# A change to a kernel

A Trainium2 kernel in raw Bass. Each change is traced through the code before it is run; then its result is given, and at the end why.

## The inputs

The reference program's inputs, by name, type and shape:

~~~text
x: float32 [16, 128, 1024]
ctx_4096: float32 [16, 128, 1024]
g_xattn: float32 [1]
g_ffn: float32 [1]
L0_xattn_weight: float32 [128, 128, 3]
L0_ffn_gate_w: float32 [1024, 8]
L0_ffn_up_w: float32 [1024, 2048]
L0_ffn_down_w: float32 [2048, 1024]
L0_ffn_fc1_w: float32 [1024, 512]
L0_ffn_fc2_w: float32 [512, 1024]
L0_ffn_expert_w: float32 [512, 512]
L0_ffn_ln_gamma: float32 [1024]
L0_ffn_ln_beta: float32 [1024]
~~~

## The kernel

This version passes the check below. Parts that the changes do not touch are left out, as marked.

~~~python
from contextlib import ExitStack
import concourse.bass as bass
from concourse import mybir
ALU = mybir.AluOpType
ACT = mybir.ActivationFunctionType
AX = mybir.AxisListType
F32 = mybir.dt.float32
F16 = mybir.dt.float16
BF16 = mybir.dt.bfloat16
I32 = mybir.dt.int32
RMAX = bass.bass_isa.ReduceOp.max
RADD = bass.bass_isa.ReduceOp.add
P = 128
LN_EPS = 1e-5
COS_EPS = 1e-8
LOG_ACT = 10
LOG_W = 14
LAT_SHIFT = -15
HID_SHIFT = -45
WX, WG, WF1, WUP, W2E, WDN = range(6)
LO, HI = 0, 1
def flamingo_block(nc, x, ctx, g_xattn, g_ffn, w_xattn, w_gate, w_up, w_down, w_fc1, w_fc2,
                   w_expert, ln_gamma, ln_beta, out):
    B, C, T = x.shape
    INT = w_up.shape[1]
    LAT = w_fc1.shape[1]
    NE = w_gate.shape[1]
    KB = T // P
    IT = INT // P
    LT = LAT // P
    BB = 4
# ... lines 32 to 34 left out
    HALF = T // 2
    G = 3
    NR = 4
    CH = T // 32
    UIN = 16 * G * G
    with ExitStack() as es:
        def sb(name, shape, dt):
            return es.enter_context(nc.sbuf_tensor(name, shape, dt))
        def ps(name, shape):
            return es.enter_context(nc.psum_tensor(name, shape, F32))
        def sem(name):
            return es.enter_context(nc.semaphore(name))
        pair_dram = nc.dram_tensor("pair_scratch", (UT, P, 2 * KB * P), F16, kind="Internal").ap()
        side_dram = nc.dram_tensor("side_scratch", (B * T + 2,), F32, kind="Internal").ap()
        self_dram = nc.dram_tensor("self_scratch", (B * T,), F32, kind="Internal").ap()
        big = sb("big", [P, IT * T], F32)
        up_raw = big[:, :].rearrange("p (k i) -> p k i", k=KB)
        dn = big[:, :].bitcast(F16).rearrange("p (c s h) -> p c s h", c=IT, s=2)
        fc2_raw = big[:, 0:LT * T].rearrange("p (m h) -> p m h", m=LT)
        fc1_raw = big[:, (KB - 2) * INT:].rearrange("p (k l) -> p k l", k=KB)
        w2_raw = sb("w2", [P, LT, T], F32)
        w2 = w2_raw[:, :, :].bitcast(F16).rearrange("p l (s h) -> p l s h", s=2)
        gate = sb("gate", [P, KB, 2 * NE], F16)
        wx = sb("wx", [P, G, 2, P], F16)
        xT_f = sb("xT", [P, KB * TOK], F32)
        xT = xT_f[:, :].bitcast(F16).rearrange("p (k s t) -> p k s t", k=KB, s=2)
        fc1_staging = xT_f[:, :].bitcast(F16).rearrange("p (b s k i) -> p b s k i", b=LT, s=2, k=KB)
        ctx_first = xT_f[:, :].rearrange("p (j t) -> p j t", j=BB)
# ... lines 63 to 66 left out
        staging = hid[:, half_hid:].bitcast(F16).rearrange("p (b s k i) -> p b s k i", b=NR, s=2, k=KB)
# ... lines 68 to 73 left out
        ring = ring_f[:, :, :].bitcast(F16).rearrange("p r (s k i) -> p r s k i", s=2, k=KB)
        wx_raw = ring_f[:, 3, 0:G * P]
        gate_raw = ring_f[:, 3, G * P:G * P + KB * NE].rearrange("p (k e) -> p k e", k=KB)
        home = sb("home", [P, BB, T], F32)
        fc1_junk = home[:, 0:2, :].bitcast(BF16).rearrange("p b (k l) -> p (b k) l", l=LAT)
        ET = home[:, 2:4, :].rearrange("p a (b l) -> p (a b) l", b=2)
# ... lines 80 to 93 left out
        U = [ring_f[:, 0:G, :].bitcast(F16).rearrange("p g (s t) -> p g s t", s=2),
             lgb[:, 0:G * T].bitcast(F16).rearrange("p (g s t) -> p g s t", g=G, s=2)]
        sim_side = [side_a[:, :], spare[4]]
        sim_self = [ring_f[:, 3, :], bet]
        x_buf = [work[:, 0, :], work[:, 1, :], x_tail[:, 0, :], x_tail[:, 1, :]]
        prod_first = [w2_raw[:, 2, :], w2_raw[:, 3, :]]
# ... lines 100 to 110 stand in the diff
        fro = sb("fro", [P, LT + IT], F32)
        amr = sb("amr", [P, 8], F32)
        wexp = sb("wexp", [P, 8], I32)
        wsc = sb("wsc", [P, 8], F32)
        wp = sb("wp", [P, 8], F32)
        coef = sb("coef", [P, 8], F32)
        c_x, c_s, c_r = (coef[:, k:k + 1] for k in range(3))
# ... lines 118 to 126 left out
        lg = sb("lg", [P, BB, NE], F32)
# ... lines 128 to 132 left out
        psP = ps("psP", [P, G, HALF])
        psM = ps("psM", [P, 512])
        up_bank = [psS[:, 0:512], psS[:, 512:1024], psR[:, 0:512], psR[:, 512:1024]]
        const_rdy = sem("const_rdy")
        small_in = sem("small_in")
        g_in = sem("g_in")
        e_in, f2_in, f1_in, gb_in = sem("e_in"), sem("f2_in"), sem("f1_in"), sem("gb_in")
        upraw_in = [sem(f"upraw_in{k}") for k in range(KB)]
# ... lines 141 to 150 left out
        simrow_out, edge_out = sem("simrow_out"), sem("edge_out")
        out_done = sem("out_done")
        tanh_rdy = sem("tanh_rdy")
        amax_rdy, amax_all = sem("amax_rdy"), sem("amax_all")
        scale_rdy = sem("scale_rdy")
        gb_rdy = sem("gb_rdy")
        wxT_done, wx_hi, wx_rdy = sem("wxT_done"), sem("wx_hi"), sem("wx_rdy")
        gate_hi, gate_w_rdy = sem("gate_hi"), sem("gate_w_rdy")
        eT_done, eT_rdy = sem("eT_done"), sem("eT_rdy")
# ... lines 160 to 164 left out
        dn_hi = sem("dn_hi")
        dn_rdy = [sem(f"dn_rdy{k}") for k in range(2)]
        prod1, prod0 = sem("prod1"), sem("prod0")
        prod_used = sem("prod_used")
# ... lines 169 to 174 stand in the diff
        f_hi, f_rdy = sem("f_hi"), sem("f_rdy")
        p_done, comb, left_sum = sem("p_done"), sem("comb"), sem("left_sum")
        xn_rdy, tr_done, xt_hi, xt_rdy = sem("xn_rdy"), sem("tr_done"), sem("xt_hi"), sem("xt_rdy")
        home_rdy = sem("home_rdy")
# ... lines 179 to 209 left out
        def _(sp):
# ... lines 211 to 215 left out
            def load_ctx(m, j):
                q = BB * m + j
                if j > 0:
                    sp.wait_ge(prod_used, 2 * q)
                sp.dma_start(scr[0], ctx[bass.ds(q, 1)].rearrange("o p t -> p (o t)"))\
                    .then_inc(ctx_in, 16)
            def store_sims(m):
                sp.wait_ge(simo_rdy, m + 1)
                first = BB * T * m
# ... lines 225 to 230 stand in the diff
                    for k in range(G):
                        p0 = (k - P * g) % G
                        c0 = (P * g + p0) // G
                        num = (P - p0 + G - 1) // G
                        sp.dma_start(U[j % 2][p0:p0 + G * (num - 1) + 1:G, g, :, :],
                                     fp[j][c0:c0 + num, :, k:k + T]).then_inc(u_in[j % 2], 16)
            def sims_into(q, b):
                side = side_dram[bass.ds(q * T + 1, T + 1)].rearrange("(a t) -> a t", a=1)
# ... lines 239 to 241 left out
            def phase_a_loads(m, j):
# ... lines 243 to 253 left out
                sp.wait_ge(simrow_out, rows)
# ... lines 255 to 262 left out
            def first_unfold(j):
# ... lines 264 to 267 left out
                if j == 1:
                    sp.wait_ge(eT_done, LT)
                unfold_into(j)
            def first_sims(j):
                b = j % 2
                sp.wait_ge(simrow_out, 32)
# ... lines 274 to 276 left out
                if j == 0:
                    sp.wait_ge(wxT_done, 1)
                    sp.wait_ge(gate_w_rdy, 1)
                sims_into(j, b)
            def up_half(n, phase_a, first=False):
                m = n + 1
                for t in range(UT):
                    if t == 0:
                        sp.wait_ge(p_done, 2 * BB * m)
                    if t == G:
# ... lines 287 to 307 left out
                if phase_a:
                    store_sims(m)
# ... lines 310 to 316 left out
            sp.dma_start(ctx_first[:, 0, :], ctx[0]).then_inc(ctx_first_in[0], 16)
# ... lines 318 to 321 left out
            for j in range(1, BB):
                sp.dma_start(ctx_first[:, j, :], ctx[j]).then_inc(ctx_first_in[j], 16)
            sp.dma_start(wx_raw, w_xattn.rearrange("o c k -> o (c k)")).then_inc(small_in, 16)
            sp.dma_start(gate_raw, w_gate.rearrange("(k p) e -> p k e", p=P)).then_inc(small_in, 16)
            sp.dma_start(e_raw, w_expert.rearrange("(l p) m -> p l m", p=P)).then_inc(e_in, 16)
            sp.dma_start(fc2_raw, w_fc2.rearrange("(m p) h -> p m h", p=P)).then_inc(f2_in, 16)
            sp.dma_start(fc1_raw, w_fc1.rearrange("(k p) l -> p k l", p=P)).then_inc(f1_in, 16)
            sp.wait_ge(const_rdy, 1)
# ... lines 330 to 336 stand in the diff
                first_unfold(j)
                first_sims(j)
            up_half(0, True, first=True)
            for j in range(BB):
# ... lines 341 to 355 left out
        def _(pool):
            def products(m, j):
                q = BB * m + j
                pool.wait_ge(ctx_in, 16 * (q - BB + 1))
                if j > 0:
                    pool.wait_ge(prod_used, 2 * q - 1)
# ... lines 362 to 365 left out
                pool.drain().then_inc(prod1, 1)
                pool.tensor_tensor(scr[0], scr[0], scr[0], ALU.mult).then_inc(prod0, 1)
            def pad(b):
                for c0, c1 in ((0, 1), (T + 1, T + 3), (2 * T + 3, 2 * T + 4)):
                    pool.tensor_tensor(fp_flat[b][:, c0:c1], zeros[:, 0:c1 - c0], zeros[:, 0:c1 - c0], ALU.add)
            def pads(m):
                pool.wait_ge(part_rdy, m + 1)
                pad(0)
                pool.drain().then_inc(pads_rdy, 1)
            def finish(n, j):
# ... lines 376 to 378 left out
                pool.tensor_tensor(y[:, :], y[:, :], home[:, j, :], ALU.add)
                pool.drain().then_inc(y_fin, 1)
            def keep(m, j):
                pool.wait_ge(rs_rdy[L1], BB * m + j + 1)
                pool.wait_ge(xn_rdy, BB * m + j + 1)
                pool.tensor_tensor(home[:, j, :], work[:, j % 2, :], bet, ALU.add).then_inc(home_rdy, 1)
            def dn_lo(c):
                pool.wait_ge(dn_hi, c + 1)
                pool.tensor_scalar(dn_raw(c), dn_raw(c), wsc[:, WDN:WDN + 1], 1.0, ALU.mult, ALU.mult)
# ... lines 388 to 392 left out
                    pool.wait_ge(w2_lo, l + 1)
                    pool.tensor_scalar(w2[:, l, HI, :], hi_tmp[:, l % 2, :], 1.0, 1.0, ALU.mult,
                                       ALU.mult).then_inc(w2_rdy, 1)
            pool.memset(zeros[:, :], 0.0)
# ... lines 397 to 408 stand in the diff
                pool.drain()
            for b in range(BB):
                pad(b)
            pool.drain().then_inc(pads_rdy, 1)
            pool.drain().then_inc(const_rdy, 1)
            for j in range(BB):
                pool.wait_ge(ctx_first_in[j], 16)
                if j >= 2:
                    pool.wait_ge(prod_used, 2 * (j - 2) + 1)
                c = ctx_first[:, j, :]
                pool.tensor_tensor(prod_first[j % 2][:, 0:T - 1], c[:, 0:T - 1], c[:, 1:T], ALU.mult)\
                    .then_inc(prod1, 1)
                if j == 2:
                    pool.wait_ge(amax_rdy, 1)
                    pool.partition_all_reduce(amr[:, WX:WG + 1], amx[:, WX:WG + 1], P, RMAX)\
                        .then_inc(amax_all, 1)
            pool.wait_ge(amax_rdy, 2)
            pool.partition_all_reduce(amr[:, WF1:WF1 + 1], amx[:, WF1:WF1 + 1], P, RADD).then_inc(amax_all, 1)
# ... lines 427 to 432 left out
            for j in range(BB):
                for h in range(2):
                    pool.wait_ge(comb, 2 * j + h + 1)
                    left, same = scr[j % 2][:, 0:HALF], sim_self[j % 2][:, HALF * h:HALF * h + HALF]
                    pool.tensor_tensor(left, left, same, ALU.add).then_inc(left_sum, 1)
# ... lines 438 to 440 left out
            pool.wait_ge(amax_rdy, 3)
            pool.partition_all_reduce(amr[:, W2E:W2E + 1], amx[:, W2E:W2E + 1], P, RADD).then_inc(amax_all, 1)
            def up_half(n, first=False):
                for j in range(BB):
                    if first and j == BB - 1:
                        pool.wait_ge(amax_rdy, 4)
                        pool.partition_all_reduce(amr[:, WDN:WDN + 1], amx[:, WDN:WDN + 1], P, RADD)\
                            .then_inc(amax_all, 1)
# ... lines 449 to 455 left out
                if first:
# ... lines 457 to 459 left out
                    pool.tensor_scalar(gam, gam, th[:, 1:2], 1.0, ALU.mult, ALU.mult)
                    pool.tensor_scalar(bet, bet, th[:, 1:2], 1.0, ALU.mult, ALU.mult)
                    pool.drain()
                    for k in range(BB):
                        pool.tensor_tensor(home[:, k, :], home[:, k, :], bet, ALU.add)
# ... lines 465 to 476 left out
        def _(act):
            def std(k, q):
                act.wait_ge(var_rdy[k], q + 1)
                act.activation(sd[:, k, 1:2], sd[:, k, 0:1], ACT.Sqrt).then_inc(std_rdy[k], 1)
            def norms(m):
                act.wait_ge(s0_rdy, m + 1)
                act.activation(nrm[:, 0:33], sums[:, 0:33], ACT.Sqrt).then_inc(nrm_rdy, 1)
            def f_pairs(m, j):
# ... lines 485 to 492 left out
                else:
                    act.wait_ge(part_rdy, m + 1)
# ... lines 495 to 497 left out
                act.activation(scr[b], x_buf[j] if first else work[:, j % 2, :], ACT.Identity,
                               bias=rs[:, LX, 1:2] if not first else rs_x[:, 1, j:j + 1],
                               scale=rs[:, LX, 0:1] if not first else rs_x[:, 0, j:j + 1])
                act.drain()
                act.activation(fp[j if first else 0][:, 0, 1:T + 1], scr[b], ACT.Copy).then_inc(f_hi, 1)
            def x1_normal(m, j):
# ... lines 504 to 506 left out
                act.activation(scr[j % 2 if first else 0], x_buf[j] if first else work[:, j % 2, :],
                               ACT.Identity, bias=rs[:, L1, 1:2], scale=rs[:, L1, 0:1]).then_inc(xn_rdy, 1)
            def xt_his(m, j, h):
                bank = psM[:, :] if isinstance(m, int) and m == 0 else psP[:, h, :]
                act.wait_ge(tr_done, 2 * (BB * m + j) + h + 1)
                act.activation(xT[:, 4 * h:4 * h + 4, 0, P * j:P * j + P],
                               bank.rearrange("p (k t) -> p k t", k=4), ACT.Copy).then_inc(xt_hi, 1)
            def finish(n, j):
# ... lines 515 to 517 left out
                act.activation(y[:, :], y[:, :], ACT.Identity, bias=rs[:, LY, 1:2],
                               scale=rs[:, LY, 0:1]).then_inc(y_nrm, 1)
# ... lines 520 to 522 left out
            def take_s(n, j, phase_a):
# ... lines 524 to 526 left out
                act.activation(y[:, :], psS[:, :], ACT.Copy, scale=c_s).then_inc(s_evac, 1)
            def up_half(n, phase_a, first=False):
                m = n + 1
                for t in range(UT):
# ... lines 531 to 542 left out
                    if t < LT:
                        act.activation(lat[:, t, 0, :], bank, ACT.Copy, scale=2.0 ** LAT_SHIFT)\
                            .then_inc(l_hi, 1)
                    else:
# ... lines 547 to 550 left out
                        act.activation(buf, bank, ACT.Relu, scale=2.0 ** HID_SHIFT).then_inc(relu_rdy, 1)
                        act.wait_ge(sq_hid, i + 1)
                        act.activation(hT[:, t - LT, 0, :], buf, ACT.Copy).then_inc(h_hi, 1)
                    if phase_a and t == SUMS_T + 1:
                        norms(m)
                    if phase_a and t == LNX_T:
                        std(LX, BB * m)
                    if first:
# ... lines 559 to 562 left out
                        for c in range(*DN_SQUARE.get(t, (0, 0))):
# ... lines 564 to 566 left out
                            act.activation(hi_tmp[:, 0, :].bitcast(BF16), dn_raw(c), ACT.Square,
                                           accum_out=fro[:, LT + c:LT + c + 1])
# ... lines 569 to 571 left out
            def w2_split_hi(l):
                act.wait_ge(scale_rdy, 4)
                if l >= 2:
                    act.wait_ge(w2_rdy, l - 1)
                act.activation(hi_tmp[:, l % 2, :], w2_raw[:, l, :], ACT.Copy, scale=wsc[:, W2E:W2E + 1])\
                    .then_inc(w2_hi, 1)
            def dn_split_hi(c):
                act.wait_ge(scale_rdy, 5)
                if c >= 2:
                    act.wait_ge(dn_rdy[c % 2], c // 2)
                act.activation(dn[:, c, HI, :], dn_raw(c), ACT.Copy, scale=wsc[:, WDN:WDN + 1])\
                    .then_inc(dn_hi, 1)
            def tile_hi(it):
                act.wait_ge(scale_rdy, 3)
                if it >= NR:
                    act.wait_ge(stg_out[it % NR], 16 * (it // NR))
                act.activation(staging[:, it % NR, 0, :, :], up_raw[:, :, P * it:P * it + P], ACT.Copy,
                               scale=wsc[:, WUP:WUP + 1]).then_inc(stg_hi, 1)
# ... lines 590 to 593 left out
            def down_half(n, phase_a, first=False):
# ... lines 595 to 614 left out
                else:
                    std(LY, B - 1)
                    act.wait_ge(rs_rdy[LY], B)
                    for h in range(2):
                        yh = y[:, HALF * h:HALF * h + HALF]
                        act.activation(yh, yh, ACT.Identity, bias=rs[:, LY, 1:2], scale=rs[:, LY, 0:1])\
# ... lines 621 to 627 left out
            def up_squares(k):
# ... lines 629 to 634 left out
                act.activation(squares[n % 2], up_raw[:, k, :], ACT.Square).then_inc(sq_rdy, 1)
            def w2_evac(l):
                act.wait_ge(w2_done, l + 1)
                if l == 2:
                    act.wait_ge(part_rdy, 1)
                act.activation(w2_raw[:, l, :], (psS if l % 2 == 0 else psR)[:, :], ACT.Copy)\
                    .then_inc(w2_out, 1)
            def w2_squares(l):
                act.drain()
                act.activation(squares[0][:, 0:T], w2_raw[:, l, :], ACT.Square, accum_out=fro[:, l:l + 1])
                act.drain().then_inc(w2_sq, 1)
            act.wait_ge(g_in, 32)
            act.activation(th[:, :], g_col[:, :], ACT.Tanh).then_inc(tanh_rdy, 1)
            for j in range(BB):
                act.wait_ge(prod1, j + 1)
                act.activation(ctx_first[:, j, :], ctx_first[:, j, :], ACT.Square).then_inc(prod0, 1)
                if j == 0:
# ... lines 652 to 676 stand in the diff
                act.activation(fc1_staging[:, t, 0], fc1_raw[:, :, P * t:P * t + P], ACT.Copy,
                               scale=wsc[:, WF1:WF1 + 1]).then_inc(fc1_hi, 1)
            for t in range(LT):
                act.wait_ge(fc1_rdy, t + 1)
                act.dma_start(pair_dram[t], fc1_staging[:, t].rearrange("p s k i -> p (s k i)"))\
# ... lines 682 to 721 left out
        def _(dve):
            def half_stats(k, src, h):
                dve.bn_stats(st[:, k, h, :], src[:, HALF * h:HALF * h + HALF])
            def stats(k, src, mvk, sdk, halves=(0, 1)):
                for h in halves:
                    half_stats(k, src, h)
# ... lines 728 to 730 left out
                dve.tensor_scalar(sdk[:, 0:1], mvk[:, 1:2], LN_EPS, None, ALU.add).then_inc(var_rdy[k], 1)
            def scale_bias(k, q, scale, mvk, sdk, rsk):
                dve.wait_ge(std_rdy[k], q + 1)
                dve.reciprocal(sdk[:, 2:3], sdk[:, 1:2])
# ... lines 735 to 737 left out
                dve.tensor_scalar(sdk[:, 3:4], sdk[:, 3:4], -0.5, 1.5, ALU.mult, ALU.add)
                dve.drain()
                dve.scalar_tensor_tensor(out=rsk[:, 0:1], in0=sdk[:, 2:3], scalar=scale,
# ... lines 741 to 745 left out
            def normalise(k, q, src, scale, halves=(0, 1)):
                stats(k, src, mv[:, k, :], sd[:, k, :], halves)
                scale_bias(k, q, scale, mv[:, k, :], sd[:, k, :], rs[:, k, :])
            def sum_products(m, j, which):
                first = isinstance(m, int) and m == 0
                q = BB * m + j
                if which == 1:
                    dve.wait_ge(prod1, q + 1)
                    if j == 0 and not (isinstance(m, int) and m <= 1):
                        dve.wait_ge(out_done, 16 * BB * (m - 1))
                    src = prod_first[j % 2] if first else sides_a[:, 0:T]
                else:
                    dve.wait_ge(prod0, q + 1)
                    src = ctx_first[:, j, :] if first else scr[0]
                dve.transpose(y[:, :], src).then_inc(prod_used, 1)
                dve.drain()
                dve.tensor_reduce(part[:, which, CH * j:CH * j + CH],
                                  y[:, :].rearrange("p (c a) -> p c a", a=32), AX.X, ALU.add)
                if which == 0 and j == BB - 1:
                    dve.drain().then_inc(part_rdy, 1)
                else:
                    dve.drain()
            def cosines(m):
                dve.wait_ge(sums_done, m + 1)
                dve.tensor_copy(sums[:, 0:65], psM[:, 0:65])
                dve.drain().then_inc(s0_rdy, 1)
                dve.wait_ge(nrm_rdy, m + 1)
                a, b, c = nrm[:, 0:33], nt[:, 0, 0:33], nt[:, 1, 0:33]
                dve.tensor_scalar(a, a, COS_EPS, None, ALU.max)
                dve.drain()
                dve.reciprocal(b, a)
                dve.drain()
                dve.tensor_tensor(c, sums[:, 0:33], b, ALU.mult)
                dve.drain()
                dve.tensor_tensor(a, a, c, ALU.add)
                dve.drain()
                dve.tensor_scalar(a, a, 0.5, COS_EPS, ALU.mult, ALU.max)
                dve.drain()
                dve.tensor_tensor(nt[:, 0, 0:32], nrm[:, 0:32], nrm[:, 1:33], ALU.mult)
                dve.tensor_tensor(nt[:, 1, 0:32], nrm[:, 0:32], nrm[:, 0:32], ALU.mult)
                dve.drain()
                dve.reciprocal(nt[:, :, 0:32], nt[:, :, 0:32])
                dve.drain()
                if not (isinstance(m, int) and m == 0):
# ... lines 790 to 795 stand in the diff
                f, pair = (scr[j % 2], fp[j]) if first else (scr[0], fp[0])
                dve.wait_ge(f_hi, BB * m + j + 1)
                dve.tensor_tensor(pair[:, 1, 1:T + 1], f, pair[:, 0, 1:T + 1], ALU.subtract)\
                    .then_inc(f_rdy, 1)
            def combine(m, j):
# ... lines 801 to 808 left out
                for h in range(2):
# ... lines 810 to 814 left out
                    dve.scalar_tensor_tensor(out=left, in0=psP[:, 0, :], scalar=c_x,
                                             in1=sim_side[b][:, t0:t0 + HALF], op0=ALU.mult, op1=ALU.mult)
                    dve.scalar_tensor_tensor(out=same, in0=psP[:, 1, :], scalar=c_x, in1=same,
                                             op0=ALU.mult, op1=ALU.mult)
                    dve.scalar_tensor_tensor(out=right, in0=psP[:, 2, :], scalar=c_x,
# ... lines 820 to 822 left out
                    if not first:
                        dve.tensor_tensor(left, left, same, ALU.add)
                    dve.tensor_tensor(xh, xh, right, ALU.add)
# ... lines 826 to 830 left out
                    dve.tensor_tensor(xh, xh, left, ALU.add)
                    dve.drain()
                    half_stats(L1, xr, h)
                normalise(L1, q, xr, 2.0 ** LOG_ACT, ())
            def x_stats(m, j):
                dve.wait_ge(x_in[j % 2], (2 * m + j // 2) * 16)
                normalise(LX, BB * m + j, work[:, j % 2, :], 2.0 ** LOG_ACT)
            def x_stats_first():
# ... lines 839 to 847 left out
                dve.tensor_scalar(v, mv_x[:, :, 1], LN_EPS, None, ALU.add)
                dve.drain().then_inc(var_rdy[LX], BB)
                dve.wait_ge(std_rdy[LX], BB)
                dve.reciprocal(r, s)
# ... lines 852 to 856 left out
                dve.tensor_scalar(c, c, -0.5, 1.5, ALU.mult, ALU.add)
                dve.drain()
                dve.scalar_tensor_tensor(out=rs_x[:, 0, :], in0=r, scalar=2.0 ** LOG_ACT, in1=c,
# ... lines 860 to 864 left out
            def xt_los(m, j, halves=(0, 1)):
                for h in halves:
                    bank = psM[:, :] if isinstance(m, int) and m == 0 else psP[:, h, :]
# ... lines 868 to 871 left out
            def pow2(lo, hi, src, mult, add):
                dve.tensor_scalar(src, src, 2.0 ** -80, None, ALU.max)
                dve.drain()
                dve.tensor_scalar(wexp[:, lo:hi], src.bitcast(I32), mult, add, ALU.mult, ALU.add)
                dve.drain()
                dve.tensor_scalar(wsc[:, lo:hi].bitcast(I32), wexp[:, lo:hi], -2.0 ** 23,
                                  (254 + LOG_W) * 2.0 ** 23, ALU.mult, ALU.add)
                dve.tensor_scalar(wp[:, lo:hi].bitcast(I32), wexp[:, lo:hi], 2.0 ** 23, None, ALU.mult)
                dve.drain()
            def take_r(n, j):
# ... lines 882 to 884 left out
                dve.scalar_tensor_tensor(out=y[:, :], in0=psR[:, :], scalar=rw[:, j:j + 1], in1=y[:, :],
                                         op0=ALU.mult, op1=ALU.add).then_inc(r_evac, 1)
# ... lines 887 to 889 left out
            def routing(n):
                dve.wait_ge(gate_done, n + 1)
                lgp = psM[:, 128:128 + BB * 2 * NE].rearrange("p (j s e) -> p j s e", j=BB, s=2)
                dve.tensor_copy(lg[:, :, :], lgp[:, :, 0, :])
                dve.drain()
                dve.tensor_tensor(lg[:, :, :], lg[:, :, :], lgp[:, :, 1, :], ALU.add)
# ... lines 896 to 899 left out
                dve.tensor_tensor(rw[:, :], top[:, :, 0], top[:, :, 1], ALU.add)
# ... lines 901 to 903 left out
            def w2_split_lo(l):
                dve.wait_ge(w2_hi, l + 1)
                dve.scalar_tensor_tensor(out=w2[:, l, LO, :], in0=w2_raw[:, l, :], scalar=wsc[:, W2E:W2E + 1],
                                         in1=hi_tmp[:, l % 2, :], op0=ALU.mult, op1=ALU.subtract)\
                    .then_inc(w2_lo, 1)
            def dn_lo(c):
                dve.wait_ge(dn_hi, c + 1)
                dve.scalar_tensor_tensor(out=dn[:, c, LO, :], in0=dn_raw(c), scalar=wsc[:, WDN:WDN + 1],
                                         in1=dn[:, c, HI, :], op0=ALU.mult, op1=ALU.subtract)\
                    .then_inc(dn_rdy[0], 1)
            def tile_lo(it):
                dve.wait_ge(stg_hi, it + 1)
                dve.scalar_tensor_tensor(out=staging[:, it % NR, 1, :, :], in0=up_raw[:, :, P * it:P * it + P],
                                         scalar=wsc[:, WUP:WUP + 1], in1=staging[:, it % NR, 0, :, :],
                                         op0=ALU.mult, op1=ALU.subtract).then_inc(stg_rdy, 1)
            def norm_sum(k, c0, c1):
                dve.tensor_reduce(amx[:, k:k + 1], fro[:, c0:c1], AX.X, ALU.add)
                dve.drain().then_inc(amax_rdy, 1)
            def norm_scale(k, turn):
                dve.wait_ge(amax_all, turn)
                pow2(k, k + 1, amr[:, k:k + 1], 2.0 ** -24, 63.5)
            def up_half(n, phase_a, first=False):
                m = n + 1
                for t in range(UT):
                    bank = up_bank[t % NR]
# ... lines 929 to 943 left out
                    for j in range(BB if phase_a else 0):
                        if t in (sim_tile(first, j), sim_tile(first, j) + 1):
                            sum_products(m, j, 1 if t == sim_tile(first, j) else 0)
# ... lines 947 to 950 left out
                    if phase_a and t == SUMS_T + 1:
                        cosines(m)
# ... lines 953 to 957 left out
                    if first and t == SCALE_T:
                        norm_scale(WDN, 4)
                        dve.tensor_scalar(coef[:, 4:5], wp[:, WUP:WUP + 1], wp[:, WUP:WUP + 1],
                                          wp[:, WDN:WDN + 1], ALU.mult, ALU.mult)
                        dve.drain()
                        dve.tensor_scalar(c_s, coef[:, 4:5], 2.0 ** -17, None, ALU.mult)
                        dve.drain().then_inc(scale_rdy, 1)
# ... lines 965 to 971 left out
            def down_half(n, phase_a, first=False):
                m = n + 1
                for j in range(BB):
                    if phase_a:
                        f_los(m, j)
# ... lines 977 to 994 left out
            def last_rows():
                j = BB - 1
                dve.wait_ge(s_evac, B)
                for h in range(2):
                    yh = y[:, HALF * h:HALF * h + HALF]
                    dve.wait_ge(r_half, h + 1)
                    dve.scalar_tensor_tensor(out=yh, in0=psR[:, HALF * h:HALF * h + HALF],
                                             scalar=rw[:, j:j + 1], in1=yh, op0=ALU.mult, op1=ALU.add)
# ... lines 1003 to 1005 left out
                for h in range(2):
                    cols = slice(HALF * h, HALF * h + HALF)
                    dve.wait_ge(nrm_half, h + 1)
                    dve.tensor_tensor(y[:, cols], y[:, cols], gam[:, cols], ALU.mult)
                    dve.drain()
# ... lines 1011 to 1032 stand in the diff
                                     op1=ALU.subtract).then_inc(wx_rdy, 1)
            dve.wait_ge(gate_hi, 1)
# ... lines 1035 to 1041 stand in the diff
            for t in range(LT):
                dve.wait_ge(fc1_hi, t + 1)
                dve.scalar_tensor_tensor(out=fc1_staging[:, t, 1], in0=fc1_raw[:, :, P * t:P * t + P],
                                         scalar=wsc[:, WF1:WF1 + 1], in1=fc1_staging[:, t, 0],
                                         op0=ALU.mult, op1=ALU.subtract).then_inc(fc1_rdy, 1)
            for j in range(BB):
                combine(0, j)
            dve.wait_ge(sq_used, KB)
            dve.tensor_reduce(amx[:, 6:7], psS[:, :], AX.X, ALU.max)
            dve.tensor_reduce(amx[:, 7:8], psR[:, :], AX.X, ALU.max)
            dve.drain().then_inc(norms_read, 1)
            dve.tensor_tensor(amr[:, WUP:WUP + 1], amx[:, 6:7], amx[:, 7:8], ALU.max)
            dve.drain()
            pow2(WUP, WUP + 1, amr[:, WUP:WUP + 1], 2.0 ** -24, 63.5)
            dve.drain().then_inc(scale_rdy, 1)
# ... lines 1057 to 1060 left out
            dve.tensor_scalar(coef[:, 5:6], wp[:, WF1:WF1 + 1], wp[:, W2E:W2E + 1], wp[:, WG:WG + 1],
                              ALU.mult, ALU.mult)
            dve.drain()
            dve.tensor_scalar(c_r, coef[:, 5:6], 2.0 ** -(2 * LOG_ACT + 3 * LOG_W + LAT_SHIFT), None, ALU.mult)
            dve.drain().then_inc(scale_rdy, 1)
# ... lines 1066 to 1073 left out
        def _(pe):
            def quadrant_sums(m):
                pe.wait_ge(part_rdy, m + 1)
                n = BB * CH
                pe.matmul(psM[:, 0:32], part[:, 0, 0:n], fold[:, :], start=True, stop=True)
# ... lines 1079 to 1084 stand in the diff
                b = j % 2 if first else 0
                if h == 1:
# ... lines 1087 to 1092 stand in the diff
                    pe.wait_ge(u_in[0], UIN * (q - 1))
                    pe.wait_ge(xt_rdy, 2 * q)
                t0 = HALF * h
                for g in range(G):
                    for n, (w, v) in enumerate(((0, 0), (0, 1), (1, 0))):
                        mm = pe.matmul(psP[:, g, :], wx[:, g, w, :], U[b][:, g, v, t0:t0 + HALF],
                                       start=(n == 0), stop=(n == 2))
                mm.then_inc(p_done, 1)
            def turn(m, j):
                pe.wait_ge(xn_rdy, BB * m + j + 1)
                for h in range(2):
                    for k in range(4):
                        mm = pe.transpose(psP[:, h, P * k:P * k + P],
                                          scr[0][:, P * (4 * h + k):P * (4 * h + k) + P], ident[:, :])
# ... lines 1107 to 1115 stand in the diff
                                      scr[j % 2][:, P * (4 * h + k):P * (4 * h + k) + P], ident[:, :])
                mm.then_inc(tr_done, 1)
            def up_half(n, phase_a):
                m = n + 1
                pe.wait_ge(xt_rdy, 2 * BB * m)
                for t in range(UT):
# ... lines 1122 to 1126 left out
                    for k in range(KB):
                        for a, b in ((0, 0), (0, 1), (1, 0)):
                            mm = pe.matmul(up_bank[t % NR], ring[:, t % NR, a, k, :], xT[:, k, b, :],
                                           start=(k == 0 and a == 0 and b == 0),
                                           stop=(k == KB - 1 and a == 1))
                    mm.then_inc(up_done, 1)
                    if phase_a and t == SUMS_T:
                        if not (isinstance(n, int) and n == 0):
                            pe.wait_ge(rw_rdy, n)
                        quadrant_sums(m)
                if phase_a:
                    pe.wait_ge(simo_rdy, m + 1)
                for j in range(BB):
                    c0 = 128 + 2 * NE * j
                    for k in range(KB):
                        pe.matmul(psM[:, c0:c0 + 2 * NE], xT[:, k, 0, P * j:P * j + P], gate[:, k, :],
                                  start=(k == 0), stop=False, skip_group_check=True)
                        mm = pe.matmul(psM[:, c0:c0 + NE], xT[:, k, 1, P * j:P * j + P], gate[:, k, 0:NE],
                                       start=False, stop=(k == KB - 1), skip_group_check=True)
                mm.then_inc(gate_done, 1)
            def shared(j, i0, i1, first=False):
                for i in range(i0, i1):
                    if first:
                        pe.wait_ge(dn_rdy[i % 2], i // 2 + 1)
                    for a, b in ((0, HI), (0, LO), (1, HI)):
                        for h in range(2):
                            mm = pe.matmul(psS[:, HALF * h:HALF * h + HALF], hT[:, i, a, P * j:P * j + P],
# ... lines 1154 to 1156 left out
                return mm
            def routed(j, l0, l1, halves=(0, 1)):
                for l in range(l0, l1):
                    for a, b in ((0, HI), (0, LO), (1, HI)):
                        for h in halves:
                            mm = pe.matmul(psR[:, HALF * h:HALF * h + HALF], lat[:, l, a, P * j:P * j + P],
# ... lines 1163 to 1165 left out
                return mm
            def down_half(n, phase_a, first=False):
                m = n + 1
                for j in range(BB):
# ... lines 1170 to 1192 left out
                        for h in range(2):
                            routed(j, 0, LT, (h,)).then_inc(r_half, 1)
                        continue
                    routed(j, 0, LT - 1)
# ... lines 1197 to 1207 stand in the diff
                    mm = pe.transpose(up_bank[k][:, P * l:P * l + P], e_raw[:, l, P * k:P * k + P], ident[:, :])
                mm.then_inc(eT_done, 1)
            def expert_fc2(l):
                pe.wait_ge(eT_rdy, LT)
# ... lines 1212 to 1215 left out
                for k in range(LT):
                    for h in range(2):
                        mm = pe.matmul(acc[:, HALF * h:HALF * h + HALF], ET[:, k, P * l:P * l + P],
                                       fc2_raw[:, k, HALF * h:HALF * h + HALF],
                                       start=(k == 0), stop=(k == LT - 1))
                mm.then_inc(w2_done, 1)
            def column_norms(k):
                n = UP_ORDER.index(k)
                pe.wait_ge(sq_rdy, n + 1)
                if n == 0:
                    pe.wait_ge(w2_out, LT)
                for b in range(4):
# ... lines 1228 to 1237 stand in the diff
            expert_fc2(3)
            for j in range(BB):
                for k in UP_SQ[j]:
                    column_norms(k)
# ... lines 1242 to 1275 left out
~~~

## The check

Each version is built for the chip and then run in the instruction-level simulator with its race detector on. The run must end, and the outputs must be finite and agree with the reference within bounds. A version can fail by a data race, a semaphore race, a deadlock, NaN or inf, wrong values, a read of memory that it has not written, or a refusal by the build. The simulator fills memory that was never written with NaN and refuses most reads of bytes that still belong to an earlier tile.

## Change 1, to the kernel above

~~~diff
--- before.py
+++ after.py
@@ -100,11 +100,15 @@
         ident = sb("ident", [P, P], F32)
         fold = sb("fold", [P, 32], F32)
         ones_b = sb("ones_b", [P, P], BF16)
+        ones_f = sb("ones_f", [P, 1], F32)
+        step = sb("step", [P, P], F32)
+        wrap = sb("wrap", [P, P], F32)
         part = sb("part", [P, 2, BB * CH + 1], F32)
         sums = sb("sums", [P, 72], F32)
         nrm = sb("nrm", [P, 36], F32)
         nt = sb("nt", [P, 2, 36], F32)
         simo = sb("simo", [P, 2, 32], F32)
+        sim_rows = sb("sim_rows", [2 * BB * KB, P], F32)
         g_col = sb("g_col", [P, 2], F32)
         th = sb("th", [P, 2], F32)
         amx = sb("amx", [P, 8], F32)
@@ -169,6 +173,7 @@
         part_rdy = sem("part_rdy")
         pads_rdy = sem("pads_rdy")
         sums_done, s0_rdy, nrm_rdy, simo_rdy = sem("sums_done"), sem("s0_rdy"), sem("nrm_rdy"), sem("simo_rdy")
+        n0_rdy, n1_done, simT_done, sim_rows_rdy = sem("n0_rdy"), sem("n1_done"), sem("simT_done"), sem("sim_rows_rdy")
         var_rdy = [sem(f"var_rdy{k}") for k in range(3)]
         std_rdy = [sem(f"std_rdy{k}") for k in range(3)]
         rs_rdy = [sem(f"rs_rdy{k}") for k in range(3)]
@@ -225,6 +230,13 @@
                 sp.dma_start(side_dram[bass.ds(first + 2, BB * T)].rearrange("(c t) -> c t", t=32), simo[:, 0, :])\
                     .then_inc(simrow_out, 16)
                 sp.dma_start(self_dram[bass.ds(first, BB * T)].rearrange("(c t) -> c t", t=32), simo[:, 1, :])\
+                    .then_inc(simrow_out, 16)
+            def store_first_sims():
+                sp.wait_ge(sim_rows_rdy, 1)
+                n = BB * KB
+                sp.dma_start(side_dram[2:2 + BB * T].rearrange("(c t) -> c t", t=P), sim_rows[0:n, :])\
+                    .then_inc(simrow_out, 16)
+                sp.dma_start(self_dram[0:BB * T].rearrange("(c t) -> c t", t=P), sim_rows[n:2 * n, :])\
                     .then_inc(simrow_out, 16)
             def unfold_into(j):
                 for g in range(G):
@@ -330,7 +342,7 @@
             sp.dma_start(side_dram[0:2].rearrange("(a t) -> a t", a=1), zeros[0:1, :]).then_inc(edge_out, 16)
             first_unfold(0)
             first_unfold(1)
-            store_sims(0)
+            store_first_sims()
             first_sims(0)
             first_sims(1)
             for j in range(2, BB):
@@ -397,12 +409,20 @@
             pool.memset(ident[:, :], 0.0)
             pool.memset(ones_b[:, :], 1.0)
             pool.memset(fold[:, :], 0.0)
+            pool.memset(ones_f[:, :], 1.0)
+            pool.memset(step[:, :], 0.0)
+            pool.memset(wrap[:, :], 0.0)
             pool.memset(part[:, :, BB * CH:], 1.0)
+            pool.memset(nrm[:, BB * KB:BB * KB + 1], 1.0)
             for b in range(2):
                 pool.memset(prod_first[b][:, T - 1:T], 0.0)
             pool.drain()
             pool.affine_select(out=ident[:, :], in_=ident[:, :], compare_op=ALU.not_equal, fill=1.0,
                                base=0, pattern=[[-1, P]], channel_multiplier=1)
+            pool.affine_select(out=step[:, :], in_=step[:, :], compare_op=ALU.not_equal, fill=1.0,
+                               base=-1, pattern=[[-1, P]], channel_multiplier=1)
+            pool.affine_select(out=wrap[:, :], in_=wrap[:, :], compare_op=ALU.not_equal, fill=1.0,
+                               base=P - 1, pattern=[[-1, P]], channel_multiplier=P)
             for k in range(4):
                 pool.affine_select(out=fold[:, :], in_=fold[:, :], compare_op=ALU.not_equal, fill=1.0,
                                    base=-32 * k, pattern=[[-1, 32]], channel_multiplier=1)
@@ -652,25 +672,24 @@
                     act.wait_ge(var_rdy[LX], BB)
                     act.activation(sd_x[:, 1, :], sd_x[:, 0, :], ACT.Sqrt).then_inc(std_rdy[LX], BB)
                 f_pairs(0, j)
-                if j == 1:
-                    for k in range(LT):
-                        act.wait_ge(eT_done, k + 1)
-                        act.activation(ET[:, k, :], up_bank[k], ACT.Copy).then_inc(eT_rdy, 1)
-                if j == 2:
-                    act.wait_ge(scale_rdy, 1)
-                    act.wait_ge(wxT_done, 1)
-                    act.activation(wx[:, :, 0, :], psM[:, 0:G * P].rearrange("p (g o) -> p g o", g=G), ACT.Copy,
-                                   scale=wsc[:, WX:WX + 1]).then_inc(wx_hi, 1)
-                    act.activation(gate[:, :, 0:NE], gate_raw, ACT.Copy, scale=wsc[:, WG:WG + 1])\
-                        .then_inc(gate_hi, 1)
-                    act.wait_ge(f1_in, 16)
-                    act.activation(fc1_junk, fc1_raw, ACT.Square, accum_out=amx[:, WF1:WF1 + 1])\
-                        .then_inc(amax_rdy, 1)
+            act.wait_ge(s0_rdy, 1)
+            act.activation(nrm[:, 0:BB * KB], sums[:, 0:BB * KB], ACT.Sqrt).then_inc(nrm_rdy, 1)
+            act.wait_ge(scale_rdy, 1)
+            act.wait_ge(wxT_done, 1)
+            act.activation(wx[:, :, 0, :], psM[:, 0:G * P].rearrange("p (g o) -> p g o", g=G), ACT.Copy,
+                           scale=wsc[:, WX:WX + 1]).then_inc(wx_hi, 1)
+            act.activation(gate[:, :, 0:NE], gate_raw, ACT.Copy, scale=wsc[:, WG:WG + 1]).then_inc(gate_hi, 1)
+            for k in range(LT):
+                act.wait_ge(eT_done, k + 1)
+                act.activation(ET[:, k, :], up_bank[k], ACT.Copy).then_inc(eT_rdy, 1)
+            act.wait_ge(simT_done, 1)
+            act.activation(sim_rows[:, :], psP[0:2 * BB * KB, 1, 0:P], ACT.Copy).then_inc(sim_rows_rdy, 1)
+            act.wait_ge(f1_in, 16)
+            act.activation(fc1_junk, fc1_raw, ACT.Square, accum_out=amx[:, WF1:WF1 + 1]).then_inc(amax_rdy, 1)
             for k in UP_ORDER[0:2]:
                 load_up(k)
             w2_evac(0)
             w2_evac(1)
-            norms(0)
             act.wait_ge(scale_rdy, 2)
             act.wait_ge(part_rdy, 1)
             for t in range(LT):
@@ -790,6 +809,33 @@
                     dve.wait_ge(simrow_out, 32 * m)
                 dve.tensor_tensor(simo[:, 0, :], sums[:, 33:65], nt[:, 0, 0:32], ALU.mult)
                 dve.tensor_tensor(simo[:, 1, :], sums[:, 0:32], nt[:, 1, 0:32], ALU.mult)
+                dve.drain().then_inc(simo_rdy, 1)
+            def first_cosines():
+                n = BB * KB
+                dve.wait_ge(sums_done, 1)
+                dve.tensor_copy(sums[:, 0:2 * n], psP[:, 0, 0:2 * n])
+                dve.drain().then_inc(s0_rdy, 1)
+                dve.drain().then_inc(part_rdy, 1)
+                dve.wait_ge(nrm_rdy, 1)
+                a, b, c = nrm[:, 0:n], nt[:, 0, 0:n], nt[:, 1, 0:n]
+                dve.tensor_scalar(a, a, COS_EPS, None, ALU.max)
+                dve.drain()
+                dve.reciprocal(b, a)
+                dve.drain()
+                dve.tensor_tensor(c, sums[:, 0:n], b, ALU.mult)
+                dve.drain()
+                dve.tensor_tensor(a, a, c, ALU.add)
+                dve.drain()
+                dve.tensor_scalar(a, a, 0.5, COS_EPS, ALU.mult, ALU.max)
+                dve.drain().then_inc(n0_rdy, 1)
+                dve.tensor_tensor(nt[:, 1, 0:n], a, a, ALU.mult)
+                dve.wait_ge(n1_done, 1)
+                dve.tensor_tensor(nt[:, 0, 0:n], a, psP[:, 2, 0:n], ALU.mult)
+                dve.drain()
+                dve.reciprocal(nt[:, :, 0:n], nt[:, :, 0:n])
+                dve.drain()
+                dve.tensor_tensor(simo[:, 0, :], sums[:, n:2 * n], nt[:, 0, 0:n], ALU.mult)
+                dve.tensor_tensor(simo[:, 1, :], sums[:, 0:n], nt[:, 1, 0:n], ALU.mult)
                 dve.drain().then_inc(simo_rdy, 1)
             def f_los(m, j):
                 first = isinstance(m, int) and m == 0
@@ -1011,22 +1057,20 @@
                     dve.tensor_tensor(y[:, cols], y[:, cols], home[:, j, cols], ALU.add)
                     dve.drain().then_inc(fin_half, 1)
             x_stats_first()
-            for j in range(BB):
-                sum_products(0, j, 1)
-                if j == 0:
-                    dve.wait_ge(small_in, 32)
-                    dve.tensor_reduce(amx[:, WX:WX + 1], wx_raw, AX.X, ALU.max, apply_absolute_value=True)
-                    dve.tensor_reduce(amx[:, WG:WG + 1], gate_raw, AX.XY, ALU.max, apply_absolute_value=True)
-                    dve.drain().then_inc(amax_rdy, 1)
-                sum_products(0, j, 0)
-                if j == 1:
-                    dve.wait_ge(amax_all, 1)
-                    pow2(WX, WG + 1, amr[:, WX:WG + 1], 2.0 ** -23, 0.0)
-                    dve.drain().then_inc(scale_rdy, 1)
-                    dve.wait_ge(tanh_rdy, 1)
-                    dve.tensor_scalar(c_x, wp[:, WX:WX + 1], th[:, 0:1], 2.0 ** -(LOG_ACT + LOG_W), ALU.mult,
-                                      ALU.mult)
-                f_los(0, j)
+            f_los(0, 0)
+            dve.wait_ge(small_in, 32)
+            dve.tensor_reduce(amx[:, WX:WX + 1], wx_raw, AX.X, ALU.max, apply_absolute_value=True)
+            dve.tensor_reduce(amx[:, WG:WG + 1], gate_raw, AX.XY, ALU.max, apply_absolute_value=True)
+            dve.drain().then_inc(amax_rdy, 1)
+            f_los(0, 1)
+            dve.wait_ge(amax_all, 1)
+            pow2(WX, WG + 1, amr[:, WX:WG + 1], 2.0 ** -23, 0.0)
+            dve.drain().then_inc(scale_rdy, 1)
+            dve.wait_ge(tanh_rdy, 1)
+            dve.tensor_scalar(c_x, wp[:, WX:WX + 1], th[:, 0:1], 2.0 ** -(LOG_ACT + LOG_W), ALU.mult, ALU.mult)
+            f_los(0, 2)
+            f_los(0, 3)
+            first_cosines()
             dve.wait_ge(wx_hi, 1)
             dve.scalar_tensor_tensor(out=wx[:, :, 1, :], in0=psM[:, 0:G * P].rearrange("p (g o) -> p g o", g=G),
                                      scalar=wsc[:, WX:WX + 1], in1=wx[:, :, 0, :], op0=ALU.mult,
@@ -1035,7 +1079,6 @@
             dve.scalar_tensor_tensor(out=gate[:, :, NE:2 * NE], in0=gate_raw, scalar=wsc[:, WG:WG + 1],
                                      in1=gate[:, :, 0:NE], op0=ALU.mult, op1=ALU.subtract)\
                 .then_inc(gate_w_rdy, 1)
-            cosines(0)
             dve.wait_ge(amax_all, 2)
             pow2(WF1, WF1 + 1, amr[:, WF1:WF1 + 1], 2.0 ** -24, 63.5)
             dve.drain().then_inc(scale_rdy, 1)
@@ -1079,6 +1122,17 @@
                 pe.matmul(psM[:, 32:33], part[:, 0, 1:n + 1], fold[:, 0:1], start=True, stop=True)
                 pe.matmul(psM[:, 33:65], part[:, 1, 0:n], fold[:, :], start=True, stop=True)\
                     .then_inc(sums_done, 1)
+            def first_sums(j):
+                for which in (1, 0):
+                    pe.wait_ge(prod1 if which == 1 else prod0, j + 1)
+                    if which == 1 and j == 0:
+                        pe.wait_ge(const_rdy, 1)
+                    src = prod_first[j % 2] if which == 1 else ctx_first[:, j, :]
+                    for k in range(KB):
+                        c = BB * KB * which + KB * j + k
+                        mm = pe.matmul(psP[:, 0, c:c + 1], src[:, P * k:P * k + P], ones_f[:, :],
+                                       start=True, stop=True)
+                    mm.then_inc(prod_used, 1)
             def xattn(m, j, h):
                 first = isinstance(m, int) and m == 0
                 q = BB * m + j
@@ -1087,6 +1141,9 @@
                     pe.wait_ge(comb, 2 * q + 1)
                 elif first:
                     pe.wait_ge(u_in[b], UIN * (j // 2 + 1))
+                    if j == 0:
+                        pe.wait_ge(wx_rdy, 1)
+                        pe.wait_ge(sim_rows_rdy, 1)
                     if j > 0:
                         pe.wait_ge(comb, 2 * j)
                 else:
@@ -1107,9 +1164,7 @@
                     mm.then_inc(tr_done, 1)
             def turn_first(j, h):
                 pe.wait_ge(xn_rdy, j + 1)
-                if j == 0 and h == 0:
-                    pe.wait_ge(s0_rdy, 1)
-                else:
+                if j > 0 or h > 0:
                     pe.wait_ge(xt_rdy, 2 * j + h)
                 for k in range(4):
                     mm = pe.transpose(psM[:, P * k:P * k + P],
@@ -1197,11 +1252,14 @@
                     if phase_a:
                         turn(m, j)
                     routed(j, LT - 1, LT).then_inc(r_done, 1)
-            pe.wait_ge(const_rdy, 1)
+            for j in range(BB - 1):
+                first_sums(j)
             pe.wait_ge(small_in, 32)
             for g in range(G):
                 mm = pe.transpose(psM[:, P * g:P * g + P], wx_raw[:, P * g:P * g + P], ident[:, :])
             mm.then_inc(wxT_done, 1)
+            first_sums(BB - 1)
+            pe.drain().then_inc(sums_done, 1)
             pe.wait_ge(e_in, 16)
             for k in range(LT):
                 for l in range(LT):
@@ -1228,10 +1286,15 @@
                     mm = pe.matmul(up_bank[b], ones_b[:, :], squares[n % 2][:, 512 * b:512 * b + 512],
                                    start=(n == 0), stop=(n == KB - 1), skip_group_check=True)
                 mm.then_inc(sq_used, 1)
+            pe.wait_ge(n0_rdy, 1)
+            n = BB * KB
+            pe.matmul(psP[:, 2, 0:n], step[:, :], nrm[:, 0:n], start=True, stop=False)
+            pe.matmul(psP[:, 2, 0:n], wrap[:, :], nrm[:, 1:n + 1], start=False, stop=True).then_inc(n1_done, 1)
+            pe.wait_ge(simo_rdy, 1)
+            pe.transpose(psP[0:2 * n, 1, 0:P], simo[:, :, :].rearrange("p s t -> p (s t)"), ident[:, :])\
+                .then_inc(simT_done, 1)
             expert_fc2(0)
             expert_fc2(1)
-            pe.wait_ge(wx_rdy, 1)
-            quadrant_sums(0)
             xattn(0, 0, 0)
             expert_fc2(2)
             xattn(0, 0, 1)
~~~

### Trace

1. Hunks in order.
 - Buffers: adds `ones_f`, `step`, `wrap`, `sim_rows`, 4+512+512+512 bytes per partition.
 - Semaphores: adds `n0_rdy`, `n1_done`, `simT_done`, `sim_rows_rdy`.
 - SP: `store_first_sims` replaces `store_sims(0)`.
 - Pool: memsets for `ones_f`, `step`, `wrap` and column 32 of `nrm`; two `affine_select`.
 - ACT: `ET`, `wx`, `gate` and fc1 work moves after the j loop; a square root and a `sim_rows` copy are added; `norms(0)` goes.
 - DVE: `first_cosines` is new; the eight first `sum_products` calls and `cosines(0)` go.
 - PE: `first_sums`, a shift matmul pair, a transpose; new waits in `xattn`; `turn_first` loses its `s0_rdy` wait; `quadrant_sums(0)` goes.

2. Sizes. `fold` has 32 columns and `psM` 512; `bank.rearrange("p (k t) -> p k t", k=4)` and `4 * h + k` give KB=8, so T=1024, HALF=512, CH=32, BB*KB=32. The three slices of `psP` are one 2 KiB bank each. The added tensors' sizes sum to 1540 bytes per partition; the total cannot be formed because allocations are left out.

3. Are the sums right? For j=0, which=1, k=0: c=32, output `psP[:, 0, 32:33]`, stationary `src[:, 0:128]`, moving `ones_f` [128,1]. Output partition t holds the sum over channels. For j=3, which=0, k=7: c=31. The last column is 32+24+7=63, inside `sums[:, 0:64]`. Each column is a single matmul with `start=True`. The Trainium skill's PSUM page says that flag clears bits over the whole bank, not data, and nothing in bank 0 accumulates across matmuls, so neighbours survive. Column T-1 of each `prod_first` is zeroed by Pool, and PE waits `const_rdy` at j=0 before reading it or `ones_f`.

4. Does `prod_used` keep its meaning? PE increments in order which=1, which=0 per j, eight in total, like the removed calls. Pool at j=2 waits 1, which is the read of `prod_first[0]`; at j=3 it waits 3, the read of `prod_first[1]`. DVE's ninth increment belongs to a later block. Could it mix with PE's? DVE passes `sums_done` in `first_cosines` first, and that follows a PE drain after all eight. The increments are ordered.

5. The shifted norm. `step` is 1 where -1+p-i=0, so p=i+1 and out[i]=nrm[i+1]. `wrap` is 1 where 127+128p-i=0, only p=0, i=127, so out[127,c]=nrm[0,c+1]. For c=31 that is column 32, the memset 1.0; ACT writes only `nrm[:, 0:32]`, so it stays. At c=7 the neighbour belongs to the next batch, but the side sum there is zero. The pair accumulates `start=True` then `start=False` over the same 32 columns and 128 partitions of bank 2. PE has waited `const_rdy`, and `n0_rdy` follows a DVE drain.

6. DVE aliasing inside `first_cosines`. `b` is `nt[:,0]` and `c` is `nt[:,1]`. After `n0_rdy` only `a` is needed, so `nt[:, 1, 0:n]` may be overwritten with a*a. `nt[:, 0, 0:n]` takes one SBUF and one PSUM input, within the one-PSUM-input limit. A drain precedes the reciprocal, another precedes the `simo` products. `simo` is [P,2,32] and n=32, fully written.

7. Transpose and store. Input [128,64], identity [128,128], output `psP[0:64, 1, 0:128]`: row 32s+c. `sim_rows` has 2*4*8=64 rows. Rows 0:32 go to `side_dram[2:4098]` with t=128, rows 32:64 to `self_dram`. Flat index 128c+t is the token index, as KB*j+k blocks concatenate to T*j+128k. Two DMAs give `simrow_out` 32, the value `first_sims` waits for and the value later `cosines` multiplies by m.

8. PSUM banks between engines. DVE reads bank 0 after `sums_done`, bank 2 after `n1_done`; ACT reads bank 1 after `simT_done`. `xattn(0,0,0)` rewrites all three; does it wait on all readers? It has `pe.wait_ge(wx_rdy, 1)`, issued by DVE after `first_cosines`, and `pe.wait_ge(sim_rows_rdy, 1)`, from ACT's copy. All three are covered. `psM` holds the transposed `wx_raw`; ACT reads, then DVE after `wx_hi`. The lost `s0_rdy` wait in `turn_first(0, 0)` matters only if `psM` is still being read: its `xn_rdy` and the earlier `wx_rdy` on PE's own queue close that.

9. Moved reuse of memory. `part_rdy` now comes after `sums_done`. It guards `fc1_staging` over `ctx_first` and `w2_evac(2)` over `prod_first[0]`. PE's reads finished at its drain, Pool's reads finished before `prod1`, so ACT may overwrite both. `w2_evac(3)` is later on ACT. `part` is first filled by a later block, with its memset column retained and PE past `const_rdy`.

10. Is there a cycle?
 - Early chain: Pool j=2 posts `prod1`=3 and then waits `amax_rdy` 1, which DVE posts after `f_los(0, 0)` and `small_in`. DVE waits `amax_all` 1 from Pool. Pool j=3 needs `prod_used` 3, from PE after `prod0` 1 and `prod1` 2. ACT then reaches `f_pairs(0, 3)`; its own waits are partly left out, but DVE needs only `f_hi` and `amax_all` to go on.
 - PE passes `first_sums(3)` with `prod0` 4, drains, posts `sums_done`. DVE posts `s0_rdy`; ACT posts `nrm_rdy` before any `eT_done` wait; DVE posts `n0_rdy`. PE finishes the e transposes without needing ACT, then `n1_done`; DVE posts `simo_rdy`; PE posts `simT_done`.
 - ACT evacuates `ET`, then `sim_rows`. PE's `expert_fc2(0)` waits `eT_rdy` only after `simT_done`. No circle.
 - SP: `first_unfold(1)` waits `eT_done` before `store_first_sims`; of SP, PE needs for it only loads that SP issued ahead of that wait, such as `small_in` and `e_in`. `first_sims(0)` waits `gate_w_rdy`, which DVE posts after `gate_hi`; ACT posts that before its `eT_done` loop.

11. Remaining counts. `s0_rdy`, `nrm_rdy`, `sums_done`, `simo_rdy` and `part_rdy` each rise by one for the first block, so later waits for m+1 match. `amax_rdy` 2 still comes from ACT, after `scale_rdy` 1 and hence after DVE's increment. Does the later `ET` write hit something in `home`? `fc1_junk` takes rows 0:2 and `ET` rows 2:4; the aliases in lines 80 to 93 are left out and nothing printed overlaps.

12. Weighing. No fault survives. The riskiest new access is the rewrite of `psP` by `xattn(0,0,0)` over banks that DVE and ACT read, closed by the `wx_rdy` and `sim_rows_rdy` waits. Remaining doubt is SBUF room and the unseen waits. The forecast is a pass.

Verdict before the run: it passes the check (chance of passing: 84 in 100).

### Result

The version passed the check.

## Why change 1 passed

A near version deadlocked:

~~~text
DeadlockException: Deadlock detected!
simulate(): machine quiescent with 62 timeline(s) still parked — deadlock:
  core 0 I-2043: parked on SemWait { wait: SyncWait { sync_type: semaphore, id: 210, ant_name: Some("f_hi"), wait_mode: sem_ge_imm, wait_value: Some(3), wait_reg: None }, receive_overhead_ns: 7 }
  core 0 I-3761: parked on SemWait { wait: SyncWait { sync_type: semaphore, id: 189, ant_name: Some("prod0"), wait_mode: sem_ge_imm, wait_value: Some(3), wait_reg: None }, receive_overhead_ns: 29 }
[cut]
~~~

From that version to this one (the hunks that bear on the fault; 2 others are left out):

~~~diff
--- before.py
+++ after.py
@@ -673,24 +673,20 @@
                     act.activation(sd_x[:, 1, :], sd_x[:, 0, :], ACT.Sqrt).then_inc(std_rdy[LX], BB)
                 f_pairs(0, j)
-                if j == 1:
-                    for k in range(LT):
-                        act.wait_ge(eT_done, k + 1)
-                        act.activation(ET[:, k, :], up_bank[k], ACT.Copy).then_inc(eT_rdy, 1)
-                if j == 2:
-                    act.wait_ge(scale_rdy, 1)
-                    act.wait_ge(wxT_done, 1)
-                    act.activation(wx[:, :, 0, :], psM[:, 0:G * P].rearrange("p (g o) -> p g o", g=G), ACT.Copy,
-                                   scale=wsc[:, WX:WX + 1]).then_inc(wx_hi, 1)
-                    act.activation(gate[:, :, 0:NE], gate_raw, ACT.Copy, scale=wsc[:, WG:WG + 1])\
-                        .then_inc(gate_hi, 1)
-                    act.wait_ge(f1_in, 16)
-                    act.activation(fc1_junk, fc1_raw, ACT.Square, accum_out=amx[:, WF1:WF1 + 1])\
-                        .then_inc(amax_rdy, 1)
+            act.wait_ge(s0_rdy, 1)
+            act.activation(nrm[:, 0:BB * KB], sums[:, 0:BB * KB], ACT.Sqrt).then_inc(nrm_rdy, 1)
+            act.wait_ge(scale_rdy, 1)
+            act.wait_ge(wxT_done, 1)
+            act.activation(wx[:, :, 0, :], psM[:, 0:G * P].rearrange("p (g o) -> p g o", g=G), ACT.Copy,
+                           scale=wsc[:, WX:WX + 1]).then_inc(wx_hi, 1)
+            act.activation(gate[:, :, 0:NE], gate_raw, ACT.Copy, scale=wsc[:, WG:WG + 1]).then_inc(gate_hi, 1)
+            for k in range(LT):
+                act.wait_ge(eT_done, k + 1)
+                act.activation(ET[:, k, :], up_bank[k], ACT.Copy).then_inc(eT_rdy, 1)
+            act.wait_ge(simT_done, 1)
+            act.activation(sim_rows[:, :], psP[0:2 * BB * KB, 1, 0:P], ACT.Copy).then_inc(sim_rows_rdy, 1)
+            act.wait_ge(f1_in, 16)
+            act.activation(fc1_junk, fc1_raw, ACT.Square, accum_out=amx[:, WF1:WF1 + 1]).then_inc(amax_rdy, 1)
             for k in UP_ORDER[0:2]:
                 load_up(k)
-            act.wait_ge(s0_rdy, 1)
-            act.activation(nrm[:, 0:BB * KB], sums[:, 0:BB * KB], ACT.Sqrt).then_inc(nrm_rdy, 1)
-            act.wait_ge(simT_done, 1)
-            act.activation(sim_rows[:, :], psP[0:2 * BB * KB, 1, 0:P], ACT.Copy).then_inc(sim_rows_rdy, 1)
             w2_evac(0)
             w2_evac(1)
~~~

The new dependency is that PE's `first_sums` needs ACT's squares, while ACT needs PE's later transposes. PE runs `for j in range(BB - 1): first_sums(j)`, then the `wx_raw` transposes, `first_sums(BB - 1)`, and only then the transposes ending in `mm.then_inc(eT_done, 1)`. `eT_done` therefore needs `prod0` at 4, one increment per trip of ACT's j loop.

The near version kept `act.wait_ge(eT_done, k + 1)` under `if j == 1:`. ACT had then posted `prod0` 2 and `f_hi` 2 and stopped. PE waited in `first_sums(2)` for `prod0` 3, and DVE in `f_los(0, 2)` for `f_hi` 3. Those are the two values in the message. ACT's own wait is in the cut part, so naming `eT_done` there is a reading of the code, though both values fit it.

The passing version puts the `ET` copies after the loop, so all four squares are posted first. `nrm_rdy` also precedes the `eT_done` waits, and `simT_done` follows them.

The rule comes from the code: a queue's wait must not precede its own increment on which the awaited one depends. In the earlier passing kernel DVE summed the products, and PE reached those transposes without waiting on `prod0`, so the wait at j=1 was safe.

On a chip. No chip run of this version is shown, and a pass in the simulator leaves that open.

The trace in hindsight. Step 10 decided it: it follows PE through `first_sums(3)` to the e transposes and has ACT reach `eT_done` only after the loop. It did not say that the old place, at j=1, would close a circle.

Three phrases are too wide. Step 5: "ACT writes only `nrm[:, 0:32]`"; `norms(m)` still writes `nrm[:, 0:33]`, but only for later blocks, after column 32 has been used. Step 6: "only `a` is needed"; `sums[:, 0:2 * n]` and `psP[:, 2, 0:n]` are read too, and neither is overwritten there. Step 10: "DVE needs only `f_hi` and `amax_all` to go on"; before `f_los(0, 2)` it also waits for `tanh_rdy`, which ACT posts ahead of its j loop, so no circle comes from it.

Steps 10 and 11 leaned on left-out lines, the waits in `f_pairs` and the `home` aliases. The pass settles these, and the SBUF room, for the simulator.

To carry over. When a reduction moves to another engine's queue ahead of existing work, check every wait on that existing work: a producer loop feeding the reduction must not stop midway for something queued behind it.
